# A change to a kernel

A Trainium2 kernel in raw Bass. Each change is traced through the code before it is run; then its result is given, and at the end why.

## The inputs

From the reference program:

~~~python
kernel_name = 'mk_lm_tower_d1_tok_ids1024_r4_1a863f'
~~~

The reference program's inputs, by name, type and shape:

~~~text
x: int32 [4, 512]
L0_tok_v: float32 [512, 1]
L0_tok_Wk: float32 [256, 256]
L0_tok_Wq: float32 [256, 256]
L0_tok_Wv: float32 [256, 256]
L0_attn_qkv_w: float32 [768, 256]
L0_attn_qkv_b: float32 [768]
L0_attn_out_w: float32 [256, 256]
L0_attn_out_b: float32 [256]
L0_ffn_W1: float32 [1024, 256]
L0_ffn_b1: float32 [1024]
L0_ffn_W2: float32 [256, 1024]
L0_ffn_b2: float32 [256]
L0_ffn_scale: float32 []
~~~

## The kernel

This version passes the check below. Parts that the changes do not touch are left out, as marked.

~~~python
from contextlib import ExitStack
from itertools import islice
import numpy as np
import concourse.bass as bass
from concourse import mybir
F32 = mybir.dt.float32
F32R = mybir.dt.float32r
I32 = mybir.dt.int32
ALU = mybir.AluOpType
ACT = mybir.ActivationFunctionType
AX = mybir.AxisListType
P = 128
B, T = 4, 512
D = 256
HID = 1024
HEADS, HD = 16, 16
NT = T // P
ND = D // P
NH = HID // P
GH = 4
NG = HEADS // GH
GR = GH * HD
VW = 32
MAXROW = 96
STK = MAXROW + 2
# ... lines 26 to 31 stand in the diff
    with ctx:
        def sb(name, shape, dt=F32):
            return ctx.enter_context(nc.sbuf_tensor(name, shape, dt))
        def sem(name):
            return ctx.enter_context(nc.semaphore(name))
        ident = sb("ident", [P, P])
# ... lines 38 to 40 left out
        minus_half = sb("minus_half", [P, NT])
# ... lines 42 to 44 left out
        wqkvT = [sb(f"wqkvT_{c}", [P, ND, 3 * D], F32R) for c in "hl"]
        woT = [sb(f"woT_{c}", [P, ND, D], F32R) for c in "hl"]
        qk_bias = sb("qk_bias", [P, 4])
        v_bias = sb("v_bias", [P, D])
# ... lines 49 to 51 left out
        scale = sb("scale", [P, 1])
# ... lines 53 to 58 left out
        tok = sb("tok", [P, NT, D])
        tok_n = sb("tok_n", [P, NT, D])
        h = sb("h", [P, NT, D])
        xn = sb("xn", [P, NT, D])
        xT = [sb(f"xT_{c}", [P, ND, T], F32R) for c in "hl"]
        stats = sb("stats", [P, NT, 6])
# ... lines 65 to 70 stand in the diff
        probs = sb("probs", [P, 8192])
        row_max = sb("row_max", [P, 2, GH * NT])
        neg_max = [sb(f"neg_max_{c}", [GH * NT, 2, P], F32R) for c in "hl"]
        attT = sb("attT", [P, T])
        inv_sum = sb("inv_sum", [P, NT, GH])
# ... lines 76 to 83 left out
        mixT = xT
        qgT = [hidT[c][:, 0:ND, :] for c in range(2)]
        ev = cut(pool_a, 4096 + 2560, NT, 2, D)
        tri = [k * T - P * (k * (k - 1) // 2) for k in range(NT)]
        att = [cut(pool_a, 4096, 1280), cut(pool_a, 4096 + 1280, 1280)]
# ... lines 89 to 111 stand in the diff
        w_loaded = [sem(f"w_loaded{i}") for i in range(4)]
        consts = sem("consts")
        split_h, split_l = sem("split_h"), sem("split_l")
        g_made, g_split_h = sem("g_made"), sem("g_split_h")
# ... lines 116 to 122 stand in the diff
            "scores", "reduced", "max_turned", "max_h", "max_l",
            "scoresT", "exped", "pv_done", "attT_made", "att_turned", "recip", "att_out",
            "bias_added", "proj_sum", "resid", "b2_added", "bcast",
            "w1_made", "w1_h", "w1_l", "w2_made", "w2_h", "w2_l",
# ... lines 127 to 145 stand in the diff
        def f32(ap):
            return ap.bitcast(F32)
        SPLITS = [(toep, 0, T, 0), (wvT, T, ND * D, 0), (wqkvT, 1024, ND * 3 * D, 1), (woT, 2560, ND * D, 1)]
# ... lines 149 to 153 left out
        def _(sp):
            sp.dma_start(idx_row[:, :], A["idx"][0].partition_broadcast(P)).then_inc(idx_in, 16)
            sp.dma_start(idx_col_i[:, :], A["idx_cols"]).then_inc(cols_in, 16)
            sp.dma_start(wstage[:, 3072:3584].rearrange("p (k n) -> p k n", k=ND),
                         A["wq"].rearrange("(k p) n -> p k n", p=P)).then_inc(w_loaded[2], 16)
            sp.dma_start(wstage[:, 3584:4096].rearrange("p (k n) -> p k n", k=ND),
                         A["wk"].rearrange("(k p) n -> p k n", p=P)).then_inc(w_loaded[2], 16)
            sp.dma_start(wstage[:, 0:T], bass.AP(A["v_pad"].tensor, 0, [[1, P], [1, T]])).then_inc(w_loaded[0], 16)
            sp.dma_start(wstage[:, T:1024].rearrange("p (k n) -> p k n", k=ND),
                         A["wvT"].rearrange("(k p) n -> p k n", p=P)).then_inc(w_loaded[0], 16)
            sp.dma_start(wstage[:, 1024:2560].rearrange("p (k n) -> p k n", k=ND),
                         A["wqkvT"].rearrange("(k p) n -> p k n", p=P)).then_inc(w_loaded[1], 16)
            sp.dma_start(wstage[:, 2560:3072].rearrange("p (k n) -> p k n", k=ND),
                         A["woT"].rearrange("(k p) n -> p k n", p=P)).then_inc(w_loaded[1], 16)
            sp.dma_start(qk_bias[:, :], A["qk_bias"]).then_inc(small_loaded, 16)
# ... lines 169 to 177 left out
            with sp.Fori(0, B) as b:
                wait = seq_waits(sp, b)
                def stack(g):
                    fb, at = g // 2, GR * (g % 2)
                    for dst, f, parts in ((k_stack, 2 + fb, (0, 1, 0)), (q_stack, fb, (0, 0, 1))):
                        for slot, part in enumerate(parts):
                            sp.dma_start(f32(dst[HD * slot:HD * (slot + 1), g % SLOTS, :]),
                                         f32(qk[part][at:at + GR, f, :])).then_inc(stack_in[g], 16)
                def stack_max(g):
                    wait("max_h", g + 1)
                    wait("max_l", g + 1)
                    for part in range(2):
                        sp.dma_start(f32(q_stack[MAXROW + part:MAXROW + part + 1, g % SLOTS, :]),
                                     f32(neg_max[part][:, g % 2, :])).then_inc(max_in[g], 16)
                seq_waits(sp, b, 1)("onehot_made", ND)
                sp.dma_start(idx_row[:, :], A["idx"][b + 2].partition_broadcast(P)).then_inc(idx_in, 16)
                wait("qk_h", 2)
                wait("qk_l", 2)
                stack(0)
                stack(1)
                wait("qk_h", 4)
                wait("qk_l", 4)
# ... lines 200 to 212 stand in the diff
            sp.wait_ge(h_free, 64 * B + 1)
        @block.gpsimd
        def _(pool):
            pool.memset(ident[:, :], 0.0).then_inc(consts, 1)
            pool.memset(causal[:, :], 1.0).then_inc(consts, 1)
            pool.memset(minus_half[:, :], -0.5).then_inc(consts, 1)
# ... lines 219 to 231 left out
            pool.memset(v_ext[:, :, :, HD:VW], 0.0).then_inc(v_set, 1)
            pool.wait_ge(v_set, 1)
            pool.memset(v_ext[:, :, :, HD:HD + 1], 1.0).then_inc(v_set, 1)
# ... lines 235 to 237 left out
            def inverse_std(wait, norm):
                wait(f"{norm}_eps", 1)
                pool.tensor_tensor(rstd[:, :], var_eps[:, :], minus_half[:, :], ALU.pow)\
                    .then_inc(S[f"{norm}_rstd"], 1)
            inverse_std(seq_waits(pool, 0), "tok")
            with pool.Fori(0, B) as b:
                wait = seq_waits(pool, b)
                pool.wait_ge(h_free, b * 64 + 1)
                for i in range(NT):
                    wait("tok_made", i + 1)
                    pool.tensor_tensor(h[:, i, :], tok[:, i, :], out_bias[:, :], ALU.add)\
                        .then_inc(S["bias_added"], 1)
                inverse_std(seq_waits(pool, b, 1), "tok")
                inverse_std(wait, "h")
                wait("h_normed", NT)
                for i in range(NT):
                    pool.tensor_tensor(h[:, i, :], h[:, i, :], b2_row[:, :], ALU.add)\
                        .then_inc(S["b2_added"], 1)
        @block.scalar
        def _(act):
            for j in range(ND):
                act.wait_ge(g_made, j + 1)
# ... lines 260 to 273 stand in the diff
                        .then_inc(S["att_h"], 1)
            def tok_out(wait, i):
# ... lines 276 to 293 stand in the diff
                        .then_inc(S["qk_h"], 1)
                def max_high(g):
                    wait("max_turned", g + 1)
                    act.activation(neg_max[0][:, g % 2, :], bank[7][0:GH * NT, 0:P], ACT.Copy, scale=-1.0)\
                        .then_inc(S["max_h"], 1)
                tok_operands_high(wait_next)
                wait("bias_added", NT)
                tok_out(wait_next, 0)
# ... lines 302 to 331 stand in the diff
                    if k >= RING:
                        wait("hid_used", k - RING + 1)
                    act.wait_ge(S["gelu_made"], b * NH + k + 1)
                    act.activation(hidT[0][:, k % RING, :], gelu[:, k, :], ACT.Copy).then_inc(S["hid_h"], 1)
                for k in range(NH):
                    wait("hid_sum", k + 1)
                    act.activation(gelu[:, k, :], bank[UP[k % 4]], ACT.Gelu, bias=b1_col[:, k:k + 1])\
# ... lines 339 to 345 stand in the diff
                if step < ND:
                    dve.tensor_scalar(onehotT[:, step, :], idx_row[:, :],
                                      row_id[:, step:step + 1], None, ALU.is_equal).then_inc(S["onehot_made"], 1)
                else:
                    i = step - ND
                    dve.tensor_scalar(onehot[:, i, :], iota_free[:, :], idx_col[:, bass.ds(seq * NT + i, 1)], None,
                                      ALU.is_equal).then_inc(S["onehot_made"], 1)
# ... lines 353 to 359 left out
            def weight_low(n):
                dst, at, width, _ = SPLITS[n]
                dve.wait_ge(split_h, n + 1)
                dve.tensor_tensor(flat(dst[1]), wstage[:, at:at + width], f32(flat(dst[0])), ALU.subtract)\
                    .then_inc(split_l, 1)
            for j in range(ND):
                dve.wait_ge(g_split_h, j + 1)
                dve.tensor_tensor(g_mat[1][:, j, :], bank[j][:, 0:D], f32(g_mat[0][:, j, :]), ALU.subtract)\
# ... lines 368 to 383 stand in the diff
                dve.tensor_tensor(diag, diag, causal[:, :], ALU.mult).then_inc(S["att_masked"], 1)
            def att_low(wait, k):
                wait("att_h", k + 1)
# ... lines 387 to 396 stand in the diff
                dve.drain()
                dve.tensor_scalar(var_eps[:, :], mean_var[:, :, 1], EPS, None, ALU.add)\
                    .then_inc(S[f"{norm}_eps"], 1)
            def apply_norm(wait, dst, src, norm):
                wait(f"{norm}_rstd", 1)
# ... lines 402 to 414 stand in the diff
                    att_low(first, k - 1)
            att_low(first, NT - 1)
# ... lines 417 to 448 stand in the diff
                    wait("scores", n + 1)
                    dve.reduce_max(row_max[:, g % 2, at:at + 1], bank[max_bank(n)], axis=AX.X)\
                        .then_inc(S["reduced"], 1)
                def max_low(g):
                    wait("max_h", g + 1)
                    dve.scalar_tensor_tensor(out=neg_max[1][:, g % 2, :], in0=bank[7][0:GH * NT, 0:P], scalar=-1.0,
                                             in1=f32(neg_max[0][:, g % 2, :]), op0=ALU.mult, op1=ALU.subtract)\
                        .then_inc(S["max_l"], 1)
                def normalise(g):
                    wait("att_turned", g + 1)
                    o = bank[7].rearrange("p (n h w) -> p n h w", n=NT, h=GH)
                    dve.reciprocal(inv_sum[:, :, :], o[:, :, :, HD]).then_inc(S["recip"], 1)
                    wait("recip", g + 1)
                    dve.tensor_tensor(
                        xn[:, :, GR * g:GR * (g + 1)].rearrange("p n (h d) -> p n h d", h=GH), o[:, :, :, 0:HD],
                        inv_sum[:, :, :].unsqueeze(3).broadcast_to([P, NT, GH, HD]), ALU.mult)\
                        .then_inc(S["att_out"], 1)
                def w1_low(i):
                    wait("w1_h", i + 1)
                    cols = slice(D * i, D * (i + 1))
                    dve.tensor_tensor(w1_now[1][:, :, cols], w1_full[:, :, cols], f32(w1_now[0][:, :, cols]),
# ... lines 470 to 485 stand in the diff
                    if k:
                        att_low(wait_next, k - 1)
                    max_of(7 + 2 * k)
# ... lines 489 to 517 stand in the diff
                        last = dve.scalar_tensor_tensor(
                            out=w1_full[:, j, D * i:D * (i + 1)], in0=bank[6 + i // 2][:, D * (i % 2):D * (i % 2 + 1)],
                            scalar=odd_scaled[:, j, i:i + 1], in1=w1_full[:, j, D * i:D * (i + 1)],
                            op0=ALU.mult, op1=ALU.add)
                    last.then_inc(S["w1_made"], 1)
# ... lines 523 to 529 stand in the diff
                            out=w2_full[:, j::ND, 64 * i:64 * (i + 1)],
                            in0=bank[i // 2][:, D * (i % 2):D * (i % 2 + 1)].rearrange("p (q r) -> p r q", r=4),
# ... lines 532 to 543 stand in the diff
                    if k >= RING:
# ... lines 545 to 555 stand in the diff
                passes = [(k, a, c) for k in range(inner) for a, c in ((0, 0), (0, 1), (1, 0))]
                for n, (k, a, c) in enumerate(passes):
                    last = pe.matmul(out, lhs(a, k), rhs(c, k), start=(n == 0), stop=(n == len(passes) - 1))
                return last
# ... lines 560 to 562 left out
            for j in range(ND):
                for k in range(ND):
                    last = pe.matmul(bank[j][:, 0:D], wq[:, k, P * j:P * (j + 1)], wk[:, k, :],
                                     start=(k == 0), stop=(k == ND - 1))
                last.then_inc(g_made, 1)
            def qg_product(j, part):
                for k in range(ND):
                    last = pe.matmul(bank[QG[2 * j + part]], g_mat[part][:, k, P * j:P * (j + 1)],
# ... lines 571 to 577 stand in the diff
                                         toep[part][:, 0:T - P * k], start=(part == 0 and k == 0),
                                         stop=(part == 1 and k == NT - 1))
# ... lines 580 to 586 stand in the diff
                    for k in range(ND):
                        last = pe.matmul(bank[EV[i]][:, D * part:D * (part + 1)],
                                         onehotT[:, k, P * i:P * (i + 1)], wvT[part][:, k, :],
# ... lines 590 to 596 stand in the diff
                wait("att_h", i + 1)
                wait("att_l", i + 1)
                split_product(bank[TOK[i]][:, 0:D],
                              lambda a, k: att[a][:, tri[k] + P * (i - k):tri[k] + P * (i - k + 1)],
                              lambda c, k: ev[:, k, c, :], i + 1).then_inc(S["tok_sum"], 1)
            pe.wait_ge(split_l, ND + 2)
            pe.wait_ge(consts, 7)
            first = seq_waits(pe, 0)
# ... lines 605 to 608 left out
            for j in range(ND):
                mix_product(first, j)
            for i in range(NT):
                ev_product(first, i)
            for k in range(NT):
# ... lines 614 to 643 stand in the diff
                        wait("qk_l", 3)
                    elif n >= 3:
                        wait("reduced", n - 2 if n < LEAD else n - 1)
                    if n % (GH * NT) == 0:
                        pe.wait_ge(stack_in[g], b * 96 + 96)
                    at = T * hd
                    pe.matmul(bank[max_bank(n)], q_stack[0:80, g % SLOTS, at + P * i:at + P * (i + 1)],
                              k_stack[0:80, g % SLOTS, at:at + T], start=True, stop=True).then_inc(S["scores"], 1)
                def turn_max(g):
                    wait("reduced", GH * NT * (g + 1))
# ... lines 654 to 696 stand in the diff
                        last = pe.transpose(bank[7][:, P * i:P * (i + 1)], attT[:, P * i:P * (i + 1)], ident[:, :])
                    last.then_inc(S["att_turned"], 1)
                MG = GH * NT
                left = iter(range(NG * MG))
                def more_scores(count):
# ... lines 702 to 707 stand in the diff
                        qg_product(j, part)
                for j in range(ND):
                    mix_product(wait_next, j)
                    more_scores(1)
# ... lines 712 to 714 left out
                for k in range(NT):
                    att_product(wait_next, k)
                    more_scores(2)
                tok_product(wait_next, 0)
                more_scores(4)
                turn_max(0)
# ... lines 721 to 751 stand in the diff
                        last = pe.matmul(bank[to][:, D * i:D * (i + 1)], ident[:, token:token + 1].broadcast_to([P, P]), xn[:, 0, :],
                                         start=True, stop=True)
                    last.then_inc(S["bcast"], 1)
                wait("xT_h", 3 * ND)
                wait("xT_l", 3 * ND)
                wait("odd_made", ND)
                def up(k):
                    if k % 2 == 0:
                        wait("w1_h", k // 2 + 1)
                        wait("w1_l", k // 2 + 1)
                    if k >= 4:
# ... lines 763 to 774 stand in the diff
                        for n, (a, c) in enumerate(((0, 0), (0, 1), (1, 0))):
                            last = pe.matmul(bank[SUM[i]][:, 0:D],
                                             hidT[a][:, k % RING, P * i:P * (i + 1)], w2_now[c][:, k, :],
                                             start=(k == 0 and n == 0), stop=(k == NH - 1 and n == 2))
# ... lines 779 to 784 stand in the diff
    order = [part * D + (g * GH + hd) * HD + d
             for part in range(2) for g in range(NG) for d in range(HD) for hd in range(GH)]
# ... lines 787 to 798 left out
def kernel(**inputs):
# ... lines 800 to 805 left out
    arrays, A = {}, {}
    for name, a in laid.items():
        a = np.ascontiguousarray(a)
        arrays[f"in_{name}_dram"] = a
        A[name] = nc.dram_tensor(f"in_{name}_dram", a.shape, mybir.dt.from_np(a.dtype), kind="ExternalInput").ap()
    A["out"] = nc.dram_tensor("out_dram", (B, T, D), F32, kind="ExternalOutput").ap()
# ... lines 812 to 814 left out
~~~

## The check

Each version is built for the chip and then run in the instruction-level simulator with its race detector on. The run must end, and the outputs must be finite and agree with the reference within bounds. A version can fail by a data race, a semaphore race, a deadlock, NaN or inf, wrong values, a read of memory that it has not written, or a refusal by the build. The simulator fills memory that was never written with NaN and refuses most reads of bytes that still belong to an earlier tile.

## Change 1, to the kernel above

~~~diff
--- before.py
+++ after.py
@@ -26,6 +26,7 @@
 SLOTS = 3
 LEAD = 24
 EPS = 1e-5
+PROBS = 4
 RING = 3
 def tower_kernel(nc, A):
     ctx = ExitStack()
@@ -65,6 +66,7 @@
         mean_var = sb("mean_var", [P, NT, 2])
         var_eps = sb("var_eps", [P, NT])
         rstd = sb("rstd", [P, NT])
+        table_switch = sb("table_switch", [P, 1])
         k_stack = sb("k_stack", [P, SLOTS, GH * T], F32R)
         q_stack = sb("q_stack", [P, SLOTS, GH * T], F32R)
         v_ext = sb("v_ext", [P, NT, HEADS, VW])
@@ -89,23 +91,19 @@
         qk = [cut(pool_a, 0, 4, T), cut(pool_a, 2048, 4, T)]
         w1_now = [cut(pool_a, 0, ND, HID), cut(pool_a, 2048, ND, HID)]
         w2_now = [cut(pool_a, 4096, NH, D), cut(pool_a, 6144, NH, D)]
-        probs_ring = probs[:, :].rearrange("p (u h m n) -> p u h m n", u=2, h=GH, m=2)
+        probs_ring = probs[:, :].rearrange("p (s h n) -> p s h n", s=PROBS, h=GH)
         w1_full = probs[:, 0:2048].rearrange("p (j n) -> p j n", j=ND)
         w2_full = probs[:, 2048:4096].rearrange("p (k n) -> p k n", k=NH)
         gelu = probs[:, 4096:8192].rearrange("p (k n) -> p k n", k=NH)
         wstage = probs[:, :]
         def pb(name, shape):
             return ctx.enter_context(nc.psum_tensor(name, shape, F32))
-        pair = [pb("pair0", [P, 2, T]), pb("pair1", [P, 2, T])]
-        duo = pb("duo", [P, 2, T])
-        solo = [pb("solo0", [P, T]), pb("solo1", [P, T])]
-        bank = [pair[0][:, 0, :], pair[0][:, 1, :], pair[1][:, 0, :], pair[1][:, 1, :],
-                duo[:, 0, :], duo[:, 1, :], solo[0][:, :], solo[1][:, :]]
+        bank = [pb(f"bank{n}", [P, T])[:, :] for n in range(8)]
         QG, MIX, EV, ATT, TOK = (0, 1, 2, 3), (0, 1), (2, 3, 0, 1), (2, 3, 0, 1), (2, 3, 0, 1)
-        TURN, QK, V = ((4, 5), (4, 5), (2, 3)), (0, 1, 6, 7), (2, 3)
+        TURN, QK, V = ((2, 3), (4, 5), (2, 3)), (0, 1, 6, 7), (2, 3)
         SUM, UP = (0, 1, 6, 7), (2, 3, 4, 5)
         def max_bank(n):
-            return 4 + (n % 3 if n < LEAD else n % 2)
+            return (4 if n < LEAD else 3) + n % 3
         idx_in = sem("idx_in")
         cols_in = sem("cols_in")
         small_loaded = sem("small_loaded")
@@ -116,7 +114,7 @@
         v_set, stacks_set = sem("v_set"), sem("stacks_set")
         idx_ready = sem("idx_ready")
         S = {n: sem(n) for n in (
-            "onehot_made", "qg_sum", "mix_sum", "ev_sum", "qg_h", "qg_l", "mix_h", "mix_l", "ev_act", "ev_dve",
+            "onehot_made", "qg_sum", "mix_sum", "ev_sum", "qg_made", "mix_h", "mix_l", "ev_made",
             "att_sum", "att_masked", "att_h", "att_l", "tok_sum", "tok_made",
             "tok_eps", "tok_rstd", "tok_normed", "h_eps", "h_rstd", "h_normed", "turned", "xT_h", "xT_l", "odd_made",
             "qk_sum", "qk_h", "qk_l", "v_sum", "v_made",
@@ -127,19 +125,19 @@
             "hid_sum", "gelu_made", "hid_h", "hid_l", "hid_used", "out_made")}
         stack_in = [sem(f"stack_in{g}") for g in range(NG)]
         max_in = [sem(f"max_in{g}") for g in range(NG)]
-        ffn_in = sem("ffn_in")
+        w1_in, w2_in = sem("w1_in"), sem("w2_in")
         h_free = sem("h_free")
         def seq_waits(eng, b, ahead=0):
             def wait(name, k):
                 eng.wait_ge(S[name], b * COUNT[name] + (ahead * COUNT[name] + k))
             return wait
         COUNT = dict(
-            onehot_made=6, qg_sum=4, mix_sum=2, ev_sum=4, qg_h=2, qg_l=2, mix_h=2, mix_l=2, ev_act=2, ev_dve=2,
+            onehot_made=6, qg_sum=4, mix_sum=2, ev_sum=4, qg_made=4, mix_h=2, mix_l=2, ev_made=4,
             att_sum=4, att_masked=4, att_h=4, att_l=4, tok_sum=4, tok_made=4,
             tok_eps=1, tok_rstd=1, tok_normed=4, h_eps=1, h_rstd=1, h_normed=4, turned=6, xT_h=6, xT_l=6, odd_made=2,
             qk_sum=4, qk_h=4, qk_l=4, v_sum=2, v_made=4,
             scores=64, reduced=64, max_turned=4, max_h=4, max_l=4,
-            scoresT=32, exped=32, pv_done=8, attT_made=4, att_turned=4, recip=4, att_out=4,
+            scoresT=64, exped=64, pv_done=16, attT_made=4, att_turned=4, recip=4, att_out=4,
             bias_added=4, proj_sum=4, resid=4, b2_added=4, bcast=4,
             w1_made=4, w1_h=4, w1_l=4, w2_made=2, w2_h=2, w2_l=2,
             hid_sum=8, gelu_made=8, hid_h=8, hid_l=8, hid_used=8, out_made=4)
@@ -200,13 +198,14 @@
                 stack(2)
                 stack_max(0)
                 stack_max(1)
-                wait("scoresT", 8)
+                wait("scoresT", GH * NT)
                 stack(3)
                 stack_max(2)
                 stack_max(3)
-                wait("pv_done", 2 * NG)
-                sp.dma_start(w1_full, A["w1T"]).then_inc(ffn_in, 16)
-                sp.dma_start(w2_full, A["w2T"]).then_inc(ffn_in, 16)
+                wait("pv_done", NG * NT - PROBS + 1)
+                sp.dma_start(w1_full, A["w1T"]).then_inc(w1_in, 16)
+                wait("pv_done", NG * NT - PROBS + 2)
+                sp.dma_start(w2_full, A["w2T"]).then_inc(w2_in, 16)
                 for i in range(NT):
                     wait("out_made", i + 1)
                     sp.dma_start(A["out"][b, P * i:P * (i + 1), :], h[:, i, :]).then_inc(h_free, 16)
@@ -260,14 +259,15 @@
                 act.activation(g_mat[0][:, j, :], bank[j][:, 0:D], ACT.Copy).then_inc(g_split_h, 1)
             def tok_operands_high(wait):
                 for j in range(ND):
-                    wait("qg_sum", 2 * j + 1)
-                    act.activation(qgT[0][:, j, :], bank[QG[2 * j]], ACT.Copy).then_inc(S["qg_h"], 1)
+                    for part in range(2):
+                        wait("qg_sum", 2 * j + part + 1)
+                        act.activation(qgT[part][:, j, :], bank[QG[2 * j + part]], ACT.Copy).then_inc(S["qg_made"], 1)
                 for j in range(ND):
                     wait("mix_sum", j + 1)
                     act.activation(mixT[0][:, j, :], bank[MIX[j]], ACT.Copy).then_inc(S["mix_h"], 1)
-                for i in (0, 2):
+                for i in range(NT):
                     wait("ev_sum", i + 1)
-                    act.activation(ev[:, i, :, :], bank[EV[i]], ACT.Copy).then_inc(S["ev_act"], 1)
+                    act.activation(ev[:, i, :, :], bank[EV[i]], ACT.Copy).then_inc(S["ev_made"], 1)
                 for k in range(NT):
                     wait("att_masked", k + 1)
                     act.activation(att[0][:, tri[k]:tri[k] + T - P * k], bank[ATT[k]][:, P * k:T], ACT.Copy)\
@@ -276,18 +276,18 @@
                 wait("tok_sum", i + 1)
                 act.activation(tok[:, i, :], bank[TOK[i]][:, 0:D], ACT.Copy, bias=0.001)\
                     .then_inc(S["tok_made"], 1)
+            def turned_high(wait, n, j):
+                wait("turned", ND * n + j + 1)
+                act.activation(xT[0][:, j, :], bank[TURN[n][j]], ACT.Copy).then_inc(S["xT_h"], 1)
             first = seq_waits(act, 0)
             tok_operands_high(first)
             for i in range(NT):
                 tok_out(first, i)
+            for j in range(ND):
+                turned_high(first, 0, j)
             act.wait_ge(small_loaded, 16 * 6)
             with act.Fori(0, B) as b:
                 wait, wait_next = seq_waits(act, b), seq_waits(act, b, 1)
-                def turned_high(n):
-                    for j in range(ND):
-                        wait("turned", ND * n + j + 1)
-                        act.activation(xT[0][:, j, :], bank[TURN[n][j]], ACT.Copy).then_inc(S["xT_h"], 1)
-                turned_high(0)
                 for n, f in enumerate((2, 0, 3, 1)):
                     wait("qk_sum", n + 1)
                     act.activation(qk[0][:, f, :], bank[QK[n]], ACT.Identity, bias=qk_bias[:, f:f + 1])\
@@ -302,30 +302,33 @@
                 max_high(0)
                 for i in range(1, NT):
                     tok_out(wait_next, i)
-                for g in range(NG):
-                    for half in range(2):
-                        u = 2 * g + half
-                        for i in range(GH):
-                            n = GH * u + i
-                            wait("scoresT", n + 1)
-                            if u >= 2 and i == 0:
-                                wait("pv_done", u - 1)
-                            act.activation(probs_ring[:, u % 2, i, :, :], pair[n % 2][:, :, :], ACT.Exp,
-                                           scale=float(HD) ** -0.5).then_inc(S["exped"], 1)
-                            if half == 1 and i == 0 and g + 1 < NG:
-                                max_high(g + 1)
-                            if half == 0 and i == 3 and g >= 1:
-                                wait("pv_done", 2 * g)
-                                act.activation(attT[:, :], bank[6], ACT.Copy).then_inc(S["attT_made"], 1)
-                wait("pv_done", 2 * NG)
+                for s in range(NG * NT):
+                    g, kb = s // NT, s % NT
+                    for i in range(GH):
+                        n = GH * s + i
+                        wait("scoresT", n + 1)
+                        if s >= PROBS and i == 0:
+                            wait("pv_done", s - PROBS + 1)
+                        act.activation(probs_ring[:, s % PROBS, i, :], bank[n % 3], ACT.Exp,
+                                       scale=float(HD) ** -0.5).then_inc(S["exped"], 1)
+                        if i == 1 and kb == 2 and g + 1 < NG:
+                            max_high(g + 1)
+                        if i == 1 and kb == 1 and g >= 1:
+                            wait("pv_done", NT * g)
+                            act.activation(attT[:, :], bank[6], ACT.Copy).then_inc(S["attT_made"], 1)
+                    if s == 12:
+                        turned_high(wait, 1, 0)
+                act.activation(table_switch[:, 0:1], minus_half[:, 0:1], ACT.Gelu)
+                wait("pv_done", NT * NG)
                 act.activation(attT[:, :], bank[6], ACT.Copy).then_inc(S["attT_made"], 1)
-                turned_high(1)
-                turned_high(2)
+                turned_high(wait, 1, 1)
+                for j in range(ND):
+                    turned_high(wait, 2, j)
                 for i in range(4):
                     wait("w1_made", i + 1)
                     cols = slice(D * i, D * (i + 1))
                     act.activation(w1_now[0][:, :, cols], w1_full[:, :, cols], ACT.Copy).then_inc(S["w1_h"], 1)
-                for j in range(ND):
+                def w2_high(j):
                     wait("w2_made", j + 1)
                     act.activation(w2_now[0][:, j::ND, :], w2_full[:, j::ND, :], ACT.Copy).then_inc(S["w2_h"], 1)
                 def hidden_high(k):
@@ -339,7 +342,12 @@
                         .then_inc(S["gelu_made"], 1)
                     if k:
                         hidden_high(k - 1)
+                    if k < ND:
+                        w2_high(k)
                 hidden_high(NH - 1)
+                for j in range(ND):
+                    turned_high(wait_next, 0, j)
+                act.activation(table_switch[:, 0:1], minus_half[:, 0:1], ACT.Exp)
         @block.vector
         def _(dve):
             def one_hot(step, seq):
@@ -368,16 +376,10 @@
                     .then_inc(split_l, 1)
             for n in (0, 1):
                 weight_low(n)
-            def qg_low(wait, j):
-                wait("qg_sum", 2 * j + 2)
-                dve.tensor_copy(qgT[1][:, j, :], bank[QG[2 * j + 1]]).then_inc(S["qg_l"], 1)
             def mix_low(wait, j):
                 wait("mix_h", j + 1)
                 dve.tensor_tensor(mixT[1][:, j, :], bank[MIX[j]], f32(mixT[0][:, j, :]), ALU.subtract)\
                     .then_inc(S["mix_l"], 1)
-            def ev_copy(wait, i):
-                wait("ev_sum", i + 1)
-                dve.tensor_copy(ev[:, i, :, :], bank[EV[i]]).then_inc(S["ev_dve"], 1)
             def att_mask(wait, k):
                 wait("att_sum", k + 1)
                 diag = bank[ATT[k]][:, P * k:P * (k + 1)]
@@ -387,10 +389,10 @@
                 cols = slice(tri[k], tri[k] + T - P * k)
                 dve.tensor_tensor(att[1][:, cols], bank[ATT[k]][:, P * k:T], f32(att[0][:, cols]),
                                   ALU.subtract).then_inc(S["att_l"], 1)
-            def variance(wait, src, made, norm):
-                for i in range(NT):
-                    wait(made, i + 1)
-                    dve.bn_stats(stats[:, i, :], src[:, i, :])
+            def row_stats(wait, src, made, i):
+                wait(made, i + 1)
+                dve.bn_stats(stats[:, i, :], src[:, i, :])
+            def variance(norm):
                 dve.drain()
                 for i in range(NT):
                     dve.bn_aggr(mean_var[:, i, :], stats[:, i, :])
@@ -402,13 +404,19 @@
                 for i in range(NT):
                     dve.tensor_scalar(dst[:, i, :], src[:, i, :], mean_var[:, i, 0:1], rstd[:, i:i + 1],
                                       ALU.subtract, ALU.mult).then_inc(S[f"{norm}_normed"], 1)
+            def turned_low(wait, n, j):
+                wait("xT_h", ND * n + j + 1)
+                dve.tensor_tensor(xT[1][:, j, :], bank[TURN[n][j]], f32(xT[0][:, j, :]),
+                                  ALU.subtract).then_inc(S["xT_l"], 1)
+            def values(wait, i):
+                wait("v_sum", i // 2 + 1)
+                dve.tensor_tensor(
+                    v_ext[:, i, :, 0:HD],
+                    bank[V[i // 2]][:, D * (i % 2):D * (i % 2 + 1)].rearrange("p (h d) -> p h d", d=HD),
+                    v_bias[:, :].rearrange("p (h d) -> p h d", d=HD), ALU.add).then_inc(S["v_made"], 1)
             first = seq_waits(dve, 0)
             for j in range(ND):
-                qg_low(first, j)
-            for j in range(ND):
                 mix_low(first, j)
-            for i in (1, 3):
-                ev_copy(first, i)
             for k in range(NT):
                 att_mask(first, k)
                 if k:
@@ -417,32 +425,25 @@
             dve.wait_ge(idx_in, 32)
             for step in range(6):
                 one_hot(step, 1)
-            variance(first, tok, "tok_made", "tok")
+            for i in range(NT):
+                row_stats(first, tok, "tok_made", i)
+            variance("tok")
             for n in (2, 3):
                 weight_low(n)
             apply_norm(first, tok_n, tok, "tok")
+            for j in range(ND):
+                turned_low(first, 0, j)
             dve.wait_ge(small_loaded, 16 * 6)
+            dve.wait_ge(v_set, 1)
+            for i in range(NT):
+                values(first, i)
             with dve.Fori(0, B) as b:
                 wait, wait_next = seq_waits(dve, b), seq_waits(dve, b, 1)
-                def turned_low(n):
-                    for j in range(ND):
-                        wait("xT_h", ND * n + j + 1)
-                        dve.tensor_tensor(xT[1][:, j, :], bank[TURN[n][j]], f32(xT[0][:, j, :]),
-                                          ALU.subtract).then_inc(S["xT_l"], 1)
-                turned_low(0)
                 for n, f in enumerate((2, 0, 3, 1)):
                     wait("qk_h", n + 1)
                     dve.scalar_tensor_tensor(out=qk[1][:, f, :], in0=bank[QK[n]],
                                              scalar=qk_bias[:, f:f + 1], in1=f32(qk[0][:, f, :]),
                                              op0=ALU.add, op1=ALU.subtract).then_inc(S["qk_l"], 1)
-                    if n != 1:
-                        continue
-                    for i in range(NT):
-                        wait("v_sum", i // 2 + 1)
-                        dve.tensor_tensor(
-                            v_ext[:, i, :, 0:HD],
-                            bank[V[i // 2]][:, D * (i % 2):D * (i % 2 + 1)].rearrange("p (h d) -> p h d", d=HD),
-                            v_bias[:, :].rearrange("p (h d) -> p h d", d=HD), ALU.add).then_inc(S["v_made"], 1)
                 def max_of(n):
                     g = n // (GH * NT)
                     at = n % (GH * NT)
@@ -470,16 +471,10 @@
                                       ALU.subtract).then_inc(S["w1_l"], 1)
                 MG = GH * NT
                 for j in range(ND):
-                    qg_low(wait_next, j)
-                for j in range(ND):
                     max_of(j)
                     mix_low(wait_next, j)
-                max_of(2)
-                max_of(3)
-                ev_copy(wait_next, 1)
-                max_of(4)
-                max_of(5)
-                ev_copy(wait_next, 3)
+                for n in range(2, 6):
+                    max_of(n)
                 for k in range(NT):
                     att_mask(wait_next, k)
                     max_of(6 + 2 * k)
@@ -489,29 +484,36 @@
                 att_low(wait_next, NT - 1)
                 for n in range(14, NG * MG):
                     max_of(n)
-                    if n % MG == 3 and n > MG:
+                    if n % MG == 2 and n > MG:
                         max_low(n // MG - 1)
-                    if n == LEAD + 31:
+                    if n == 3 * MG:
                         normalise(0)
+                normalise(1)
                 max_low(NG - 1)
-                variance(wait_next, tok, "tok_made", "tok")
-                normalise(1)
+                turned_low(wait, 1, 0)
+                for i in range(NT):
+                    row_stats(wait_next, tok, "tok_made", i)
+                variance("tok")
+                normalise(2)
                 apply_norm(wait_next, tok_n, tok, "tok")
-                normalise(2)
                 normalise(3)
-                turned_low(1)
+                turned_low(wait, 1, 1)
                 for i in range(NT):
                     wait("bias_added", i + 1)
                     wait("proj_sum", i + 1)
                     dve.tensor_tensor(h[:, i, :], bank[i][:, 0:D], h[:, i, :], ALU.add).then_inc(S["resid"], 1)
-                variance(wait, h, "resid", "h")
+                    if i:
+                        row_stats(wait, h, "resid", i - 1)
+                row_stats(wait, h, "resid", NT - 1)
+                variance("h")
                 apply_norm(wait, xn, h, "h")
-                turned_low(2)
+                for j in range(ND):
+                    turned_low(wait, 2, j)
                 for j in range(ND):
                     dve.tensor_scalar(odd_scaled[:, j, :], bank[2 + j][:, 2:18:2], scale[:, 0:1], None, ALU.mult)\
                         .then_inc(S["odd_made"], 1)
                 wait("odd_made", ND)
-                dve.wait_ge(ffn_in, b * 32 + 32)
+                dve.wait_ge(w1_in, b * 16 + 16)
                 for i in range(4):
                     wait("bcast", i // 2 + 1)
                     for j in range(ND):
@@ -523,7 +525,7 @@
                     if i:
                         w1_low(i - 1)
                 w1_low(3)
-                for j in range(ND):
+                def w2_fold(j):
                     for i in range(4):
                         wait("bcast", 2 + i // 2 + 1)
                         last = dve.scalar_tensor_tensor(
@@ -532,12 +534,18 @@
                             scalar=odd_scaled[:, j, 4 + i:5 + i], in1=w2_full[:, j::ND, 64 * i:64 * (i + 1)],
                             op0=ALU.mult, op1=ALU.add)
                     last.then_inc(S["w2_made"], 1)
-                for j in range(ND):
+                def w2_low(j):
                     wait("w2_h", j + 1)
                     dve.tensor_tensor(w2_now[1][:, j::ND, :], w2_full[:, j::ND, :], f32(w2_now[0][:, j::ND, :]),
                                       ALU.subtract).then_inc(S["w2_l"], 1)
+                dve.wait_ge(w2_in, b * 16 + 16)
+                w2_fold(0)
+                w2_fold(1)
+                w2_low(0)
                 dve.wait_ge(idx_in, b * 16 + 48)
                 for k in range(NH):
+                    if k == 1:
+                        w2_low(1)
                     if k >= 2:
                         one_hot(k - 2, b + 2)
                     wait("hid_h", k + 1)
@@ -545,11 +553,15 @@
                         wait("hid_used", k - RING + 1)
                     dve.tensor_tensor(hidT[1][:, k % RING, :], gelu[:, k, :], f32(hidT[0][:, k % RING, :]),
                                       ALU.subtract).then_inc(S["hid_l"], 1)
+                for j in range(ND):
+                    turned_low(wait_next, 0, j)
                 for i in range(NT):
                     wait("b2_added", i + 1)
                     wait("hid_used", NH)
                     dve.tensor_tensor(h[:, i, :], bank[SUM[i]][:, 0:D], h[:, i, :], ALU.add)\
                         .then_inc(S["out_made"], 1)
+                for i in range(NT):
+                    values(wait_next, i)
         @block.tensor
         def _(pe):
             def split_product(out, lhs, rhs, inner):
@@ -571,7 +583,7 @@
                                      onehotT[:, k, :], start=(k == 0), stop=(k == ND - 1))
                 last.then_inc(S["qg_sum"], 1)
             def mix_product(wait, j):
-                wait(("qg_h", "qg_l")[j], 1)
+                wait("qg_made", j + 1)
                 for part in range(2):
                     for k in range(NT):
                         last = pe.matmul(bank[MIX[j]][:, P * k:T], onehot[:, k, P * j:P * (j + 1)],
@@ -580,7 +592,7 @@
                 last.then_inc(S["mix_sum"], 1)
             def ev_product(wait, i):
                 if i < 2:
-                    wait(("qg_h", "qg_l")[i], 2)
+                    wait("qg_made", i + 3)
                 else:
                     wait("mix_l", i - 1)
                 for part in range(2):
@@ -590,7 +602,8 @@
                                          start=(k == 0), stop=(k == ND - 1))
                 last.then_inc(S["ev_sum"], 1)
             def att_product(wait, k):
-                wait(("ev_act", "ev_dve")[k % 2], k // 2 + 1)
+                wait("ev_made", k + 1)
+                wait("mix_l", ND)
                 split_product(bank[ATT[k]][:, P * k:T], lambda a, j: mixT[a][:, j, P * k:P * (k + 1)],
                               lambda c, j: qgT[c][:, j, P * k:T], ND).then_inc(S["att_sum"], 1)
             def tok_product(wait, i):
@@ -614,30 +627,33 @@
                 att_product(first, k)
             for i in range(NT):
                 tok_product(first, i)
+            def turn(n, src, j, wait_block=None):
+                for i in range(NT):
+                    if wait_block:
+                        wait_block(i)
+                    last = pe.transpose(bank[TURN[n][j]][:, P * i:P * (i + 1)],
+                                        src[:, i, P * j:P * (j + 1)], ident[:, :])
+                last.then_inc(S["turned"], 1)
+            def value_products(wait):
+                wait("xT_h", ND)
+                wait("xT_l", ND)
+                for i in range(NT):
+                    last = split_product(bank[V[i // 2]][:, D * (i % 2):D * (i % 2 + 1)],
+                                         lambda a, k: xT[a][:, k, P * i:P * (i + 1)],
+                                         lambda c, k: wqkvT[c][:, k, 2 * D:3 * D], ND)
+                    if i % 2:
+                        last.then_inc(S["v_sum"], 1)
+            first("tok_normed", NT)
+            for j in range(ND):
+                turn(0, tok_n, j)
+            pe.wait_ge(split_l, ND + len(SPLITS))
+            pe.wait_ge(v_set, 2)
+            value_products(first)
             with pe.Fori(0, B) as b:
                 wait, wait_next = seq_waits(pe, b), seq_waits(pe, b, 1)
-                def turn(n, src):
-                    for j in range(ND):
-                        for i in range(NT):
-                            last = pe.transpose(bank[TURN[n][j]][:, P * i:P * (i + 1)],
-                                                src[:, i, P * j:P * (j + 1)], ident[:, :])
-                        last.then_inc(S["turned"], 1)
-                wait("tok_normed", NT)
-                turn(0, tok_n)
-                pe.wait_ge(split_l, ND + len(SPLITS))
-                pe.wait_ge(v_set, 2)
-                wait("xT_h", ND)
-                wait("xT_l", ND)
                 for n, f in enumerate((2, 0, 3, 1)):
                     split_product(bank[QK[n]], lambda a, k: wqkvT[a][:, k, P * f:P * (f + 1)],
                                   lambda c, k: xT[c][:, k, :], ND).then_inc(S["qk_sum"], 1)
-                    if n == 1:
-                        for i in range(NT):
-                            last = split_product(bank[V[i // 2]][:, D * (i % 2):D * (i % 2 + 1)],
-                                                 lambda a, k: xT[a][:, k, P * i:P * (i + 1)],
-                                                 lambda c, k: wqkvT[c][:, k, 2 * D:3 * D], ND)
-                            if i % 2:
-                                last.then_inc(S["v_sum"], 1)
                 def scores_for_max(n):
                     g, hd, i = n // (GH * NT), n // NT % GH, n % NT
                     if n == 2:
@@ -654,43 +670,38 @@
                     if g == 0:
                         wait("qk_h", 4)
                         wait("qk_l", 4)
-                    elif g < 3:
-                        wait("max_l", g)
+                    elif g == 1:
+                        wait("max_l", 1)
                     else:
-                        wait("att_out", g - 2)
+                        wait("att_out", g - 1)
                     pe.transpose(bank[7][0:GH * NT, 0:P], row_max[:, g % 2, :], ident[:, :])\
                         .then_inc(S["max_turned"], 1)
-                def scoresT_pair(u, i):
-                    g, half, n = u // 2, u % 2, GH * u + i
-                    if half == 0 and i == 0:
+                def scoresT_block(s, i):
+                    g, kb, n = s // NT, s % NT, GH * s + i
+                    if kb == 0 and i == 0:
                         pe.wait_ge(max_in[g], b * 32 + 32)
-                    if n >= 2:
-                        wait("exped", n - 1)
-                    else:
+                    if n == 0:
                         wait_next("tok_made", NT)
-                    for m in range(2):
-                        at = T * i + P * (2 * half + m)
-                        last = pe.matmul(pair[n % 2][:, m, :], k_stack[0:STK, g % SLOTS, at:at + P],
-                                         q_stack[0:STK, g % SLOTS, T * i:T * (i + 1)], start=True, stop=True)
-                    last.then_inc(S["scoresT"], 1)
-                def weigh_values(u, m):
-                    g, half = u // 2, u % 2
-                    if m == 0:
-                        if u == 0:
-                            wait("reduced", LEAD)
-                        wait("exped", GH * (u + 1))
-                        if half == 0 and g >= 1:
-                            wait("attT_made", g)
+                    elif n >= 3:
+                        wait("exped", n - 2)
+                    pe.matmul(bank[n % 3], k_stack[0:STK, g % SLOTS, T * i + P * kb:T * i + P * (kb + 1)],
+                              q_stack[0:STK, g % SLOTS, T * i:T * (i + 1)], start=True, stop=True)\
+                        .then_inc(S["scoresT"], 1)
+                def weigh_values(s):
+                    g, kb = s // NT, s % NT
+                    if s == 0:
+                        wait("reduced", LEAD)
+                    wait("exped", GH * (s + 1))
+                    if kb == 0 and g >= 1:
+                        wait("attT_made", g)
                     for i in range(GH):
-                        last = pe.matmul(bank[6][VW * i:VW * (i + 1), :], v_ext[:, 2 * half + m, GH * g + i, :],
-                                         probs_ring[:, u % 2, i, m, :], start=(half == 0 and m == 0),
-                                         stop=(half == 1 and m == 1))
-                    if m == 1:
-                        last.then_inc(S["pv_done"], 1)
+                        last = pe.matmul(bank[6][VW * i:VW * (i + 1), :], v_ext[:, kb, GH * g + i, :],
+                                         probs_ring[:, s % PROBS, i, :], start=(kb == 0), stop=(kb == NT - 1))
+                    last.then_inc(S["pv_done"], 1)
                 def turn_out(g):
                     wait("attT_made", g + 1)
-                    if g < 2:
-                        wait("max_l", g + 3)
+                    if g + 1 < NG:
+                        wait("max_l", g + 2)
                     else:
                         wait("att_out", g)
                     for i in range(NT):
@@ -702,6 +713,7 @@
                     for n in islice(left, count):
                         scores_for_max(n)
                 wait_next("onehot_made", 6)
+                wait("qk_l", 2)
                 wait("v_made", NT)
                 for j in range(ND):
                     for part in range(2):
@@ -721,31 +733,32 @@
                 for i in range(1, NT):
                     tok_product(wait_next, i)
                     more_scores(2)
-                for u in range(2 * NG):
-                    g, half = u // 2, u % 2
+                for s in range(NG * NT):
+                    g, kb = s // NT, s % NT
                     for i in range(GH):
-                        scoresT_pair(u, i)
+                        scoresT_block(s, i)
                         more_scores(1)
-                        if half == 1 and i == 0 and g + 1 < NG:
+                        if i == 1 and kb == 2 and g + 1 < NG:
                             turn_max(g + 1)
-                        if i % 2:
-                            if u >= 1:
-                                weigh_values(u - 1, i // 2)
-                            more_scores(2)
-                    if half == 1 and g >= 1:
+                    if kb == 1 and g >= 1:
                         turn_out(g - 1)
-                weigh_values(2 * NG - 1, 0)
-                weigh_values(2 * NG - 1, 1)
+                    if s:
+                        weigh_values(s - 1)
+                    if s == 12:
+                        wait("att_out", 2)
+                        wait("reduced", NG * MG)
+                        turn(1, xn, 0)
+                weigh_values(NG * NT - 1)
                 turn_out(NG - 1)
                 wait("att_out", NG)
-                turn(1, xn)
+                turn(1, xn, 1)
                 wait("xT_h", 2 * ND)
                 wait("xT_l", 2 * ND)
                 for i in range(NT):
                     split_product(bank[i][:, 0:D], lambda a, k: xT[a][:, k, P * i:P * (i + 1)],
                                   lambda c, k: woT[c][:, k, :], ND).then_inc(S["proj_sum"], 1)
-                wait("h_normed", NT)
-                turn(2, xn)
+                turn(2, xn, 0, lambda i: wait("h_normed", i + 1))
+                turn(2, xn, 1)
                 for n, to in enumerate((6, 7, 0, 1)):
                     for i in range(2):
                         token = 2 * (2 * n + i) + 1
@@ -763,12 +776,13 @@
                         wait("gelu_made", k - 3)
                     split_product(bank[UP[k % 4]], lambda a, j: w1_now[a][:, j, P * k:P * (k + 1)],
                                   lambda c, j: xT[c][:, j, :], ND).then_inc(S["hid_sum"], 1)
-                AHEAD = 3
+                AHEAD = 4
                 for k in range(AHEAD):
                     up(k)
-                wait("w2_h", ND)
-                wait("w2_l", ND)
                 for k in range(NH):
+                    if k < ND:
+                        wait("w2_h", k + 1)
+                        wait("w2_l", k + 1)
                     wait("hid_h", k + 1)
                     wait("hid_l", k + 1)
                     for i in range(NT):
@@ -779,6 +793,12 @@
                     last.then_inc(S["hid_used"], 1)
                     if k + AHEAD < NH:
                         up(k + AHEAD)
+                    if k == NH - 2:
+                        wait_next("tok_normed", NT)
+                        for j in range(ND):
+                            turn(0, tok_n, j)
+                value_products(wait_next)
+                wait("out_made", NT)
 def _layouts(x, tok_v, tok_Wk, tok_Wq, tok_Wv, qkv_w, qkv_b, out_w, out_b, W1, b1, W2, b2, scale):
     idx = np.concatenate([np.asarray(x), np.asarray(x)[:2]])
     qkv_w, qkv_b = np.asarray(qkv_w), np.asarray(qkv_b)
~~~

### Trace

1. The diff in order:
- `PROBS = 4`; adds `table_switch` [P,1].
- `probs_ring` becomes 4 slots of 4x512. PSUM becomes eight separate banks. `TURN[0]` moves to (2,3). `max_bank` gives 4,5,6 below 24, then 3,4,5.
- Semaphores: `qg_made` (4), `ev_made` (4), `w1_in`, `w2_in`; counts `scoresT`/`exped` 64, `pv_done` 16.
- SP: `stack(3)` after `scoresT` 16; w1 load after `pv_done` 13, w2 load after 14.
- ScalarE: all qg and ev copies; exps per bank; `turned_high` split; dummy Gelu and Exp; `w2_high` inside the gelu loop.
- VectorE: split statistics, moved normalise/turn/values, `w2_low(1)` at k=1.
- TensorE: turn 0 and value products moved to prologue and loop end; one-bank score blocks; `AHEAD = 4`.

2. Probs slots. 4x4x512 = 8192, the tensor exactly. Slot 0 is columns 0:2048 = `w1_full`; slot 1 is `w2_full`; slots 2,3 are `gelu`. Exp for s=4 waits `pv_done` 1, which `weigh_values(0)` gives; s=15 waits 12, from s=11, its slot's last reader. The w1 load waits 13, so s=12 (slot 0's last use) is consumed; the w2 load waits 14, s=13 in slot 1. Gelu starts after `pv_done` 16. Each load has its own semaphore and VectorE waits b*16+16 on it, so no mixed count arises.

3. Transposed-score banks. n=0 waits next `tok_made` 4, which frees TOK banks 2,3,0,1. n=3 (bank 0) waits `exped` 1; n=63 waits 61, meaning n=60 was read, same bank 0. Correct.

4. Max-score banks. Is `wait("reduced", n - 2 if n < LEAD else n - 1)` enough for three banks? n=5 (bank 6) waits 3, so n=2 is reduced. n=24 uses bank 3, last used by tok row 1; `scoresT_block(0,0)` already waited `tok_made` 4. n=25 (bank 4) waits 24, covering n=21. n=27 (bank 3) waits 26, covering n=24. Bank 6's last score n=23 is covered by `wait("reduced", LEAD)` before `weigh_values(0)`.

5. Deadlock over scores. The printed VectorE order (6 maxima before att, 8 in it, rest after) fits 24 issued before the s loop; the ev lines are left out. Inside, one per (s,i). `turn_max(1)` at s=2,i=1 needs 32: 34 issued. `turn_max(2)` at s=6,i=1 needs 48 and `att_out` 1: 50 issued; `normalise(0)` runs after `max_of(48)`, issued at s=6,i=0, and needs `att_turned` 1 from s=5. `turn_max(3)` at s=10,i=1 needs 64 and `att_out` 2: the last score went at s=9,i=3 and `turn_out(1)` at s=9. `max_low(1)` follows n=34, issued at s=2,i=2, before s=4 needs `max_in[1]`. `max_low(2)` follows n=50, issued s=6,i=2, before s=8. `max_low(3)` precedes `turned_low(wait, 1, 0)`, so s=12 gets `max_in[3]`. No cycle.

6. Bank 7. max 0, max 1 (waits `max_l` 1), out 0 (`max_l` 2), max 2 (`att_out` 1), out 1 (`max_l` 3), max 3 (`att_out` 2), out 2 (`max_l` 4), out 3 (`att_out` 3). Every predecessor's reader is named.

7. attT and bank 6. `weigh_values(4)` waits `attT_made` 1; ScalarE writes it at s=5 after `pv_done` 4, given by s=3's weighing issued at TensorE s=4. `turn_out(0)` reads attT before `weigh_values(4)` is issued; the next attT write waits `pv_done` 8. Matmuls complete in program order by the Trainium skill's TensorE page, so the read is over. Each of the four quadrants starts its own group at kb=0.

8. Stack slots. `stack(3)` overwrites slot 0 after `scoresT` 16, all of group 0; group 0's maxima were issued earlier on TensorE. n=48 at s=6 waits `stack_in[3]`, and SP can issue it once s=3 ends and `stack_max(1)` ran at s=2. Closed.

9. qg/mix/ev/att. QG copies run 0,1,2,3 in bank order. mix 0 and 1 wait `qg_made` 1, 2; ev 0,1 wait 3, 4 (banks 2,3); ev 2,3 wait `mix_l` 1,2 (banks 0,1). att k waits `ev_made` k+1, same bank, plus `mix_l` 2. QG overwrites banks 0,1 after `qk_l` 2, and 2,3 after `v_made` 4. The bank 6 score n=2 waits `qk_l` 3.

10. Early turn at s=12. It reads xn columns 0:128, groups 0 and 1, guarded by `att_out` 2; bank 4 by `reduced` 64. `normalise(2)` writes 128:192, disjoint. xT column block 0 was last read as mixT by att products, issued earlier. ScalarE, then VectorE through `xT_h`, read bank 4. Turn 1,1 uses bank 5 after `att_out` 4.

11. h statistics. `row_stats(wait, h, "resid", i - 1)` waits that row's completion; `dve.drain()` precedes aggregation. `turn(2, xn, 0, ...)` waits each `h_normed`; h_normed 1 follows all resid reads of banks 0-3. `odd_scaled` reads banks 2,3 after the low copies, and UP waits `odd_made`.

12. FFN. up(0..3) fill banks 2..5; up(4) waits `gelu_made` 1. TensorE k=0 overwrites SUM banks 0,1,6,7 after `w2_h` 1 and `w2_l` 1, not 2. Could `w2_fold(1)` still read banks 0,1? It precedes `w2_low(0)` on VectorE, whose queue the Trainium skill's TensorE page calls strict FIFO, and `hid_l` 1 comes later still. `w2_l` 1 is raised when `w2_low(0)` completes, behind the fold in that queue, so the fold is finished. `w2_low(1)` waits `w2_h` 2, given at ScalarE k=1 after `hid_sum` 2; VectorE k=0 needs `hid_h` 1, given at that same trip earlier. `hidden_high(3)` needs `hid_used` 1, reachable.

13. Loop end. At k=6 turn 0 writes banks 2,3; their last gelu reads (k=4,5) are covered by `hid_h` 7. up(7) was issued at k=3, so xT is free. ScalarE has already issued `hidden_high(7)` when it waits `turned`, and VectorE finishes k=7 before `turned_low`. Value products wait `xT_h` and `xT_l`, which also frees banks 2,3. `out_made` 4 guards QK banks 0,1,6,7. Counts: prologue supplies turned 2, v_sum 2, v_made 4; each trip completes the next sequence's share, so the bases b*6, b*2, b*4 agree at b=0 and b=3. v_ext is rewritten after all weighings.

14. Dummy activations. `minus_half` was memset by GpSimd under `consts`; TensorE waited `consts` 7 before the `qg_product` matmuls that feed ScalarE. `table_switch` is written by one engine only and never read. Gelu(-0.5) is finite, exp too. Space: 4 bytes of payload; the total cannot be formed from printed lines.

15. Forecast: no step leaves an open fault. The riskiest new access is the k=0 SUM write under `w2_l` 1, closed by VectorE's order of `w2_fold(1)` before `w2_low(0)`. A pass is expected.

Verdict before the run: it passes the check (chance of passing: 86 in 100).

### Result

The version passed the check.

## Why change 1 passed

A near version failed with a data race:

~~~text
PsumBankConflict: PSUM bank conflict (core 0): Activation READ(bank0) and the earlier PE WRITE(bank0) both use PSUM bank 0, partitions 0-31, and nothing orders them: the earlier instruction is PE instruction #155 and engine Activation is only synchronized with PE instructions through #136.
Prior Instruction I-1646 :  PE Matmult wait:S[v_made]>=R[PE_tmp_1643] out=[dt.float32@bank0_set:[[512, 128], [1, 512]]] in=[dt.float32r@onehotT_set:[[1024, 128], [1, 512]], dt.float32r@g_mat_h_set:[[512, 128], [1, 128]]] start_tensor_calc=True stop_tensor_calc=False tile_size=(128, 128) tile_position=(0, 0) 
[cut]
~~~

From that version to this one:

~~~diff
--- before.py
+++ after.py
@@ -714,4 +714,5 @@
                         scores_for_max(n)
                 wait_next("onehot_made", 6)
+                wait("qk_l", 2)
                 wait("v_made", NT)
                 for j in range(ND):
~~~

The easiest place to break was the reuse of banks 0 and 1 at the top of a trip. `QK` and `QG` both begin with banks 0 and 1. ScalarE and VectorE read the first two `QK` products there, and TensorE then writes the next sequence's `qg_product` into them.

Besides `wait_next("onehot_made", 6)`, the kernel before the change waited only on `wait("v_made", NT)` here. That sufficed, because VectorE made the values after the n = 1 step of its qk loop (`if n != 1: continue`). So `v_made` 4 implied `qk_l` 2, which in turn implied `qk_h` 2.

The change makes this sequence's values before the trip begins, in the prologue or by `values(wait_next, i)` at the end of the previous trip. `v_made` then says nothing about the qk reads. The added `wait("qk_l", 2)` restores the order: VectorE's second low copy is done, and it had waited for ScalarE's second high copy.

The near version lacks only that line. Its message shows a PE matmul on `onehotT` and `g_mat_h`, waiting on `v_made`, that writes bank 0, and an Activation read of bank 0 that nothing orders. The read is likely the `qk[0]` activation for n = 0, since the message cuts that instruction off. The deciding rule comes from the message and the PSUM page: two engines on one bank and quadrant must be ordered.

The trace in hindsight. The forecast was right. Step 9 decided it: "QG overwrites banks 0,1 after `qk_l` 2, and 2,3 after `v_made` 4". It names the guard, though not that the old `v_made` wait had carried the same order, and step 15 ranks another access as the riskiest. Step 5 took the 24 early scores partly from left-out lines: the printed calls give 2 + 8 + 4 + 6 = 20, so 4 are unseen. Step 14 took it that `consts` 7 covers `minus_half`, with some of the `consts` increments not printed. The pass settles both for the simulator, along with the bank 7 order and the SUM write. None of this was run on a chip.

To carry over. When work is moved out of a loop trip, check each wait on its semaphore for orders it carried by engine sequence, here `v_made` implying `qk_l` 2, and find the line that now orders the reads of each reused PSUM bank.
